# A change to a kernel

A Trainium2 kernel in raw Bass. Each change is traced through the code before it is run; then its result is given, and at the end why.

## The inputs

From the reference program:

~~~python
kernel_name = 'mk_adaln_ffn_d1_seqx_r4_f74301'
_drawn_inputs = setup_inputs
def setup_inputs(seed: int=0):
    np.random.seed(seed)
    _w = jnp.asarray
    def _rec_inputs():
        import jax
        import jax.numpy as jnp
        _rk = jax.random.key(seed)
        x = -1.394e-06 + 0.9999 * jax.random.normal(jax.random.fold_in(_rk, 1), (16, 256, 512), jnp.float32)
        _lenS = 256 - jax.random.randint(jax.random.fold_in(_rk, 7), (16,), 0, max(1, 256 // 4) + 1, jnp.int32)
        _lenS2 = 256 - jax.random.randint(jax.random.fold_in(_rk, 8), (16,), 0, max(1, 256 // 4) + 1, jnp.int32)
        cond_2048 = -0.00499425 + 1.0058 * jax.random.normal(jax.random.fold_in(_rk, 11), (16, 512), jnp.float32)
        return (x, cond_2048)
    x, cond_2048 = _rec_inputs()
    def _L0_cond_setup():
        import jax, jax.numpy as jnp
        import numpy as np
        B, T, D = (16, 128, 512)
        key = jax.random.key(seed)
        k0, k1, k2, k3 = jax.random.split(key, 4)
        scale = 1.0 / np.sqrt(D)
        return {'initial_state': jax.random.normal(k0, (B, D), jnp.float32), 'inputs': jax.random.normal(k1, (B, T, D), jnp.float32), 'W_ih': jax.random.normal(k2, (D, 3 * D), jnp.float32) * scale, 'W_hh': jax.random.normal(k3, (D, 3 * D), jnp.float32) * scale, 'b_ih': jnp.zeros((3 * D,), jnp.float32), 'b_hh': jnp.zeros((3 * D,), jnp.float32)}
    _L0_cond_all = _L0_cond_setup()
    _L0_cond_in = {k: v for k, v in _L0_cond_all.items() if k in ('W_ih', 'W_hh', 'b_ih', 'b_hh')}
    del _L0_cond_all
    def _L0_ffn_setup():
        import jax, jax.numpy as jnp
        import numpy as np
        IN_F, OUT_F = (512, 512)
        N_EXPERTS, RANK, TOP_K = (8, 128, 2)
        key = jax.random.key(seed)
        k_x, k_r, k_a, k_b = jax.random.split(key, 4)
        hidden_states = jax.random.normal(k_x, (4, 1024, IN_F), dtype=jnp.float32)
        router_w = jax.random.normal(k_r, (IN_F, N_EXPERTS), dtype=jnp.float32) * IN_F ** (-0.5)
        Wa = jax.random.normal(k_a, (N_EXPERTS, IN_F, RANK), dtype=jnp.float32) * IN_F ** (-0.5)
        Wb = jax.random.normal(k_b, (N_EXPERTS, RANK, OUT_F), dtype=jnp.float32) * RANK ** (-0.5)
        return {'hidden_states': hidden_states, 'router_w': router_w, 'Wa': Wa, 'Wb': Wb}
    _L0_ffn_all = _L0_ffn_setup()
    _L0_ffn_in = {k: v for k, v in _L0_ffn_all.items() if k in ('router_w', 'Wa', 'Wb')}
    del _L0_ffn_all
    return {'x': x, 'cond_2048': cond_2048, 'L0_cond_W_ih': _L0_cond_in['W_ih'], 'L0_cond_W_hh': _L0_cond_in['W_hh'], 'L0_cond_b_ih': _L0_cond_in['b_ih'], 'L0_cond_b_hh': _L0_cond_in['b_hh'], 'L0_ffn_router_w': _L0_ffn_in['router_w'], 'L0_ffn_Wa': _L0_ffn_in['Wa'], 'L0_ffn_Wb': _L0_ffn_in['Wb']}
def setup_inputs(seed=0):
    import zlib
    import numpy as np
    out = dict(_drawn_inputs(seed))
    spreads = {'L0_cond_b_ih': (0.0, 0.1), 'L0_cond_b_hh': (0.0, 0.1)}
    factors = {}
    for name, (base, spread) in spreads.items():
        noise = np.random.default_rng([zlib.crc32(name.encode()), seed]).standard_normal(out[name].shape)
        drawn = base * np.exp(spread * noise) if base else spread * noise
        out[name] = jnp.asarray(drawn.astype(out[name].dtype))
    for name, factor in factors.items():
        out[name] = (out[name] * factor).astype(out[name].dtype)
    return out
~~~

## The kernel

This version passes the check below. Parts that the changes do not touch are left out, as marked.

~~~python
from contextlib import ExitStack
import concourse.bass as bass
from concourse import mybir
F32 = mybir.dt.float32
F16 = mybir.dt.float16
BF16 = mybir.dt.bfloat16
U32 = mybir.dt.uint32
ALU = mybir.AluOpType
ACT = mybir.ActivationFunctionType
P = 128
PART_SCALE = 128.0
PROD_SCALE = PART_SCALE * PART_SCALE
TERMS = ((0, 0), (0, 1), (1, 0))
NORM_FLOOR = 1e-12
def wait(eng, sem, value):
    if isinstance(value, int) and value <= 0:
        return
    eng.wait_ge(sem, value)
def gru_moe_kernel(nc, x, cond, W_ih, W_hh, b_ih, b_hh, router_w, Wa, Wb, out):
    B, T, D = x.shape
    NE, _, R = Wa.shape
    K = D // P
    S = P // B
    NB = T // S
    G = 3 * P
    assert B * 2 == 32 and R == P and D == K * P and K == 4 and NE == S == 8
    x_blocks = x.rearrange("b (n t) d -> n t b d", t=S)
    x_parts = x.rearrange("b (n r q) (j c) -> n j q b r c", q=2, r=S // 2, j=K)
    out_blocks = out.rearrange("b (n t) d -> n t b d", t=S)
    with ExitStack() as ctx:
        def sb(name, shape, dt=F32):
            return ctx.enter_context(nc.sbuf_tensor(name, shape, dt))
        def ps(name, shape):
            return ctx.enter_context(nc.psum_tensor(name, shape, F32))
        def sem(name):
            return ctx.enter_context(nc.semaphore(name))
        whh32 = sb("whh32", [P, K, 3, K, P])
        wih32 = sb("wih32", [P, K, 3, K, P])
        wa32 = wih32[:, :, :, :, :].rearrange("p k g j c -> p (k g j c)")[:, 0:K * NE * R].rearrange(
            "p (k e r) -> p k e r", k=K, e=NE)
        wb32 = whh32[:, :, :, :, :].rearrange("p k g j c -> p (k g j c)")[:, 0:NE * D].rearrange(
# ... lines 42 to 67 stand in the diff
        nn = sb("nn", [P, P])
        u = sb("u", [P, P])
        zt = sb("zt", [P, K, 32])
        ut = sb("ut", [P, K, 32])
        v = sb("v", [P, K, B])
        hf = sb("hf", [P, 2, K, P], F16)
        sq = sb("sq", [P, K * P])
        sq2 = sb("sq2", [P, 2 * P])
        sqs = sb("sqs", [P, P])
        logit = sb("logit", [P, NE])
        ssum = sb("ssum", [P, 1])
        norm = sb("norm", [P, 1])
        normf = sb("normf", [P, 1])
        rnorm = sb("rnorm", [P, 1])
        top = sb("top", [P, 8])
        top_at = sb("top_at", [P, 8], U32)
        top_no = sb("top_no", [P, 8])
        gap = sb("gap", [P, 2])
        wt = sb("wt", [P, 2])
        wts = sb("wts", [P, 2])
        pick = sb("pick", [P, 2, NE])
        comb = sb("comb", [P, NE])
        y = sb("y", [P, 2, 2, P], F16)
        xres = sb("xres", [P, D])
        acc = sb("acc", [P, D])
        outb = sb("outb", [P, D])
        gates = [ps(f"gates{i}", [P, 4 * P]) for i in range(2)]
# ... lines 95 to 104 stand in the diff
        hi_split = sem("hi_split")
        weights_split = sem("weights_split")
        bias_step = sem("bias_step")
        xin_loaded = sem("xin_loaded")
        cond_turned = sem("cond_turned")
# ... lines 110 to 118 stand in the diff
        n_ready = sem("n_ready")
        z_turned = sem("z_turned")
        v_ready = sem("v_ready")
        u_ready = sem("u_ready")
        u_turned = sem("u_turned")
        hhi_ready = sem("hhi_ready")
        h_ready = sem("h_ready")
        hlo_ready = sem("hlo_ready")
        hfhi_ready = sem("hfhi_ready")
        hflo_ready = sem("hflo_ready")
        sq_step = sem("sq_step")
        logits_done = sem("logits_done")
        ssum_done = sem("ssum_done")
        router_read = sem("router_read")
        top_step = sem("top_step")
        norm_ready = sem("norm_ready")
        rnorm_step = sem("rnorm_step")
        wt_ready = sem("wt_ready")
        comb_step = sem("comb_step")
        y_done = sem("y_done")
        yhi_ready = sem("yhi_ready")
        ylo_ready = sem("ylo_ready")
        o_done = sem("o_done")
# ... lines 142 to 156 stand in the diff
                               [whh[:, p, k, :, g * P:(g + 1) * P] for p in range(2)]))
        split_ih(0)
        for k in range(K):
            split_hh(k)
# ... lines 161 to 173 stand in the diff
            def load_x(blk, n):
                wait(sp, x_turned, n)
                for j in range(K):
                    for q in range(2):
                        p0 = 32 * j + B * q
                        sp.dma_start(xin[p0:p0 + B, :, :], x_parts[blk, j, q]).then_inc(xin_loaded, 16)
            def load_residual(f):
                wait(sp, acc_done, f * NE)
                sp.dma_start(xres[:, :], x_blocks[f]).then_inc(xres_loaded, 16)
            def store(f):
                wait(sp, acc_done, (f + 1) * NE)
                sp.dma_start(out_blocks[f], outb[:, :]).then_inc(out_sent, 16)
            ih_rows = W_ih.rearrange("(j k c) n -> k j c n", j=K, k=K)
            def load_ih(k):
# ... lines 188 to 217 stand in the diff
                for j in range(K):
# ... lines 219 to 251 stand in the diff
                wait(pool, h_ready, (f + 1) * S + 1)
                h = hist[:, :, :, :].rearrange("p k s b -> p (k s b)")
                nc.gpsimd.tensor_tensor(sq[:, :], h, h, ALU.mult).then_inc(sq_step, 1)
                wait(pool, sq_step, f * SQ_STEPS + 1)
                nc.gpsimd.tensor_tensor(sq2[:, :], sq[:, 0:2 * P], sq[:, 2 * P:4 * P], ALU.add).then_inc(sq_step, 1)
                wait(pool, sq_step, f * SQ_STEPS + 2)
                wait(pool, ssum_done, f)
                nc.gpsimd.tensor_tensor(sqs[:, :], sq2[:, 0:P], sq2[:, P:2 * P], ALU.add).then_inc(sq_step, 1)
            def root(f):
                wait(pool, router_read, 2 * (f + 1))
                nc.gpsimd.tensor_tensor(norm[:, :], ssum[:, :], half_pow[:, :], ALU.pow).then_inc(norm_ready, 1)
            with pool.Fori(1, NB + 1) as i:
                square(i - 1)
                root(i - 1)
        @block.scalar
        def _(act):
            for k in range(K):
                act.dma_start(whh32[:, k, :, :, :].rearrange("p g j c -> p (g j c)"),
# ... lines 270 to 288 stand in the diff
                nc.scalar.activation(hf[:, 0, :, :], hist[:, :, :, :].rearrange("p k s b -> p k (s b)"),
                                     ACT.Copy).then_inc(hfhi_ready, 1)
            def split_y(m, e):
                wait(act, y_done, m + 1)
                wait(act, o_done, m - 1 if e else m)
                nc.scalar.activation(y[:, e % 2, 0, :], ybank[e % 2][:, 0:P], ACT.Copy,
                                     scale=1 / PART_SCALE).then_inc(yhi_ready, 1)
            def weigh(f):
                wait(act, rnorm_step, (f + 1) * RN_STEPS)
                wait(act, top_step, (f + 1) * TOP_STEPS)
                nc.scalar.activation(wt[:, :], gap[:, :], ACT.Sigmoid, scale=rnorm[:, :]).then_inc(wt_ready, 1)
            def block_of(i, gru=True, ffn=True):
                for s in range(S):
                    if s == 0 and ffn:
# ... lines 303 to 310 stand in the diff
                    if ffn:
                        if s <= 6:
                            split_y((i - 1) * NE + s, s)
                        if s == 1:
                            weigh(i - 1)
                        if s == 6:
                            split_y((i - 1) * NE + 7, 7)
            def split_weights(n):
                loaded, count, src, (hi, _) = SPLITS[n]
                wait(act, loaded, count)
                nc.scalar.activation(hi, src, ACT.Copy, scale=PART_SCALE).then_inc(hi_split, 1)
            for n in range(N_GRU_SPLITS):
# ... lines 323 to 328 stand in the diff
            block_of(NB, gru=False)
        @block.vector
        def _(dve):
            def turn_x(n):
# ... lines 333 to 359 stand in the diff
                uTq = ut[:, :, B * q:B * q + B]
                nc.vector.tensor_tensor(st[:, q1, 0, :, B * q1:B * q1 + B], uTq, v[:, :, :],
                                        ALU.add).then_inc(hhi_ready, 1)
                if s == 0 and ffn:
                    wait(dve, hfhi_ready, i)
                    wait(dve, hflo_ready, i)
                    wait(dve, sq_step, (i - 1) * SQ_STEPS + 1)
                nc.vector.tensor_tensor(hist[:, :, s, :], uTq, v[:, :, :], ALU.add).then_inc(h_ready, 1)
                wait(dve, h_ready, n + 2)
                nc.vector.tensor_tensor(st[:, q1, 1, :, B * q1:B * q1 + B], hist[:, :, s, :],
                                        st[:, q1, 0, :, B * q1:B * q1 + B], ALU.subtract).then_inc(hlo_ready, 1)
            def split_states(f):
                wait(dve, hfhi_ready, f + 1)
                nc.vector.tensor_tensor(hf[:, 1, :, :], hist[:, :, :, :].rearrange("p k s b -> p k (s b)"),
                                        hf[:, 0, :, :], ALU.subtract).then_inc(hflo_ready, 1)
            def split_y(m, e):
                wait(dve, yhi_ready, m + 1)
                nc.vector.scalar_tensor_tensor(out=y[:, e % 2, 1, :], in0=ybank[e % 2][:, 0:P],
                                               scalar=1 / PART_SCALE, in1=y[:, e % 2, 0, :],
                                               op0=ALU.mult, op1=ALU.subtract).then_inc(ylo_ready, 1)
            def rank_experts(f):
# ... lines 381 to 388 left out
                nc.vector.tensor_tensor(gap[:, 0:1], top[:, 0:1], top[:, 1:2], ALU.subtract).then_inc(top_step, 1)
                nc.vector.tensor_tensor(gap[:, 1:2], top[:, 1:2], top[:, 0:1], ALU.subtract).then_inc(top_step, 1)
# ... lines 391 to 393 left out
            def invert_norm(f):
                r0 = f * RN_STEPS
                wait(dve, norm_ready, f + 1)
                nc.vector.tensor_scalar(normf[:, :], norm[:, :], NORM_FLOOR * PART_SCALE, PART_SCALE,
                                        ALU.max, ALU.mult).then_inc(rnorm_step, 1)
                wait(dve, rnorm_step, r0 + 1)
                nc.vector.reciprocal(rnorm[:, :], normf[:, :]).then_inc(rnorm_step, 1)
            def combine(f):
                c0 = f * COMB_STEPS
                wait(dve, wt_ready, f + 1)
                nc.vector.tensor_scalar(wts[:, :], wt[:, :], 1 / PROD_SCALE, None, ALU.mult).then_inc(comb_step, 1)
                wait(dve, top_step, (f + 1) * TOP_STEPS)
                wait(dve, comb_step, c0 + 1)
                for t in range(2):
                    nc.vector.tensor_scalar(pick[:, t, :], expert_no[:, :], top_no[:, t:t + 1], wts[:, t:t + 1],
                                            ALU.is_equal, ALU.mult).then_inc(comb_step, 1)
                wait(dve, comb_step, c0 + 3)
                nc.vector.tensor_tensor(comb[:, :], pick[:, 0, :], pick[:, 1, :], ALU.add).then_inc(comb_step, 1)
            def add_expert(f, e):
                m = f * NE + e
                bank = obank[e % 2]
                wait(dve, o_done, m + 1)
                if e == 0:
                    wait(dve, comb_step, (f + 1) * COMB_STEPS)
                    wait(dve, xres_loaded, 16 * (f + 1))
                if e == NE - 1:
                    wait(dve, out_sent, 16 * f)
                wait(dve, acc_done, m)
                nc.vector.scalar_tensor_tensor(out=(outb if e == NE - 1 else acc)[:, :], in0=bank[:, :],
                                               scalar=comb[:, e:e + 1], in1=(xres if e == 0 else acc)[:, :],
                                               op0=ALU.mult, op1=ALU.add).then_inc(acc_done, 1)
            def block_of(i, gru=True, ffn=True):
                f = i - 1
                for s in range(S):
                    if s == 0 and ffn:
# ... lines 429 to 438 stand in the diff
                    if ffn:
                        if s <= 6:
                            split_y(f * NE + s, s)
                        if s == 6:
                            split_y(f * NE + 7, 7)
                        if s == 0:
                            rank_experts(f)
                        if s == 1:
                            invert_norm(f)
                            combine(f)
                        if s >= 1:
                            add_expert(f, s - 1)
                        if s == 7:
# ... lines 452 to 468 stand in the diff
                dve.wait_ge(cond_turned, 1)
# ... lines 470 to 476 stand in the diff
                                        ALU.subtract).then_inc(hlo_ready, 1)
            def split_weights(n):
                _, _, src, (hi, lo) = SPLITS[n]
                wait(dve, hi_split, n + 1)
                nc.vector.scalar_tensor_tensor(out=lo, in0=src, scalar=PART_SCALE, in1=hi, op0=ALU.mult,
                                               op1=ALU.subtract).then_inc(weights_split, 1)
            for n in range(N_GRU_SPLITS):
                if n == BIAS_AT:
                    prepare_biases()
                if n == STATE_AT:
                    prepare_state()
                split_weights(n)
                if n == X_AFTER - 2:
# ... lines 490 to 518 stand in the diff
                    if pw == 0:
# ... lines 520 to 526 stand in the diff
            def logits(f):
                wait(pe, hfhi_ready, f + 1)
                wait(pe, hflo_ready, f + 1)
                wait(pe, router_read, 2 * f)
                n = 0
                for k in range(K):
                    for ph, pw in TERMS:
                        mm = nc.tensor.matmul(rbank[:, 0:NE], hf[:, ph, k, :], rw[:, pw, k, :], start=(n == 0),
                                              stop=(n == 3 * K - 1), skip_group_check=True)
                        n += 1
                mm.then_inc(logits_done, 1)
            def sum_squares(f):
                wait(pe, sq_step, (f + 1) * SQ_STEPS)
                nc.tensor.matmul(rbank[:, NE:NE + 1], sqs[:, :], ones[:, :], start=False, stop=True,
                                 skip_group_check=True).then_inc(ssum_done, 1)
            def expert_down(f, e):
# ... lines 543 to 545 left out
                for k in range(K):
                    for ph, pw in TERMS:
                        mm = nc.tensor.matmul(ybank[e % 2][:, 0:P], wa[:, pw, k, e, :], hf[:, ph, k, :],
                                              start=(n == 0), stop=(n == 3 * K - 1))
                        n += 1
                mm.then_inc(y_done, 1)
            def expert_up(f, e):
                m = f * NE + e
                bank = obank[e % 2]
                wait(pe, ylo_ready, m + 1)
                wait(pe, acc_done, m - 1 if e else m)
                for n, (ph, pw) in enumerate(TERMS):
                    mm = nc.tensor.matmul(bank[:, :], y[:, e % 2, ph, :], wb[:, pw, e, :], start=(n == 0),
                                          stop=(n == 2))
                mm.then_inc(o_done, 1)
            def block_of(i, gru=True, ffn=True):
                f = i - 1
                for s in range(S):
# ... lines 564 to 569 stand in the diff
                        if s <= 6:
                            expert_down(f, s)
                        if s == 6:
# ... lines 573 to 580 stand in the diff
                        if 1 <= s <= 6:
# ... lines 582 to 593 stand in the diff
                block_of(i)
            block_of(NB, gru=False)
_INS = ['x', 'cond_2048', 'L0_cond_W_ih', 'L0_cond_W_hh', 'L0_cond_b_ih', 'L0_cond_b_hh', 'L0_ffn_router_w',
        'L0_ffn_Wa', 'L0_ffn_Wb']
def kernel(**inputs):
    import numpy as np
    import concourse.bacc as bacc
    from concourse.bass_utils import run_bass_kernel_spmd
    nc = bacc.Bacc("TRN2", target_bir_lowering=False, num_devices=1)
    arrays, args = {}, []
    for name in _INS:
        a = np.ascontiguousarray(inputs[name])
        arrays[f"in_{name}"] = a
        args.append(nc.dram_tensor(f"in_{name}", a.shape, mybir.dt.from_np(a.dtype), kind="ExternalInput").ap())
    shape = inputs['x'].shape
    args.append(nc.dram_tensor("out_0", shape, F32, kind="ExternalOutput").ap())
    gru_moe_kernel(nc, *args)
    return run_bass_kernel_spmd(nc, [arrays], core_ids=[0]).results[0]["out_0"]
~~~

## The check

Each version is built for the chip and then run in the instruction-level simulator with its race detector on. The run must end, and the outputs must be finite and agree with the reference within bounds. A version can fail by a data race, a semaphore race, a deadlock, NaN or inf, wrong values, a read of memory that it has not written, or a refusal by the build. The simulator fills memory that was never written with NaN and refuses most reads of bytes that still belong to an earlier tile.

## Change 1, to the kernel above

~~~diff
--- before.py
+++ after.py
@@ -42,26 +42,32 @@
             "p (e n) -> p e n", e=NE)
         rw32 = sb("rw32", [P, K, NE])
         whh = sb("whh", [P, 2, K, K, G], F16)
-        wih = sb("wih", [P, 2, K, K, G], F16)
+        wih = sb("wih", [P, 2, K, 3, D], F16)
         wa = sb("wa", [P, 2, K, NE, R], F16)
         wb = sb("wb", [P, 2, NE, D], F16)
         rw = sb("rw", [P, 2, K, NE], F16)
-        bias32 = sb("bias32", [2 * K * 4, P])
-        bias_rest = sb("bias_rest", [2 * K * 4, 2, P])
-        bias_part = sb("bias_part", [2 * K * 4, 3, P], BF16)
-        bias_rows = sb("bias_rows", [P, 4 * P], BF16)
-        bias_sel = sb("bias_sel", [P, K, 32], BF16)
+        bias_ih = sb("bias_ih", [P, 3, D])
+        bias_hh = sb("bias_hh", [P, 2, D])
+        bias_in = sb("bias_in", [P, 3, D])
+        bias_hn = sb("bias_hn", [P, P])
+        ident = sb("ident", [P, P], F16)
         ones = sb("ones", [P, 1])
         half_pow = sb("half_pow", [P, 1])
         expert_no = sb("expert_no", [P, NE])
         cond_sb = sb("cond_sb", [P, P])
         cond_t = sb("cond_t", [P, K, 32])
         xin = sb("xin", [P, S // 2, P])
-        xt = sb("xt", [P, S // 2, K, 32])
-        xp = sb("xp", [P, 2, S // 2, K, 32], F16)
+        xt = sb("xt", [P, K, S // 2, 32])
+        xp = sb("xp", [P, 2, K, P], F16)
+        gi_n = sb("gi_n", [P, D])
+        gi_t = sb("gi_t", [P, D])
+        gi_p = sb("gi_p", [P, K, 2, 2, P], F16)
+        seed = sb("seed", [P, 2, S // 2, G], F16)
+        in_nat = sb("in_nat", [P, S // 2, P])
         st = sb("st", [P, 2, 2, K, 32], F16)
         hist = sb("hist", [P, K, S, B])
-        rz = sb("rz", [P, 2 * P])
+        rr = sb("rr", [P, P])
+        zz = sb("zz", [P, P])
         omz = sb("omz", [P, P])
         rhn = sb("rhn", [P, P])
         npre = sb("npre", [P, P])
@@ -95,10 +101,10 @@
         ybank = [ps(f"ybank{i}", [P, 4 * P]) for i in range(2)]
         obank = [ps(f"obank{i}", [P, 4 * P]) for i in range(2)]
         rbank = ps("rbank", [P, 4 * P])
+        gibank = ps("gibank", [P, 4 * P])
         consts_ready = sem("consts_ready")
         cond_loaded = sem("cond_loaded")
         bias_loaded = sem("bias_loaded")
-        bias_placed = sem("bias_placed")
         whh_loaded = [sem(f"whh{k}_loaded") for k in range(K)]
         wih_loaded = [sem(f"wih{k}_loaded") for k in range(K)]
         wa_loaded, wb_loaded, rw_loaded = sem("wa_loaded"), sem("wb_loaded"), sem("rw_loaded")
@@ -110,9 +116,16 @@
         x_turned = sem("x_turned")
         xhi_ready = sem("xhi_ready")
         xlo_ready = sem("xlo_ready")
-        xpart_done = sem("xpart_done")
+        gi_done = sem("gi_done")
+        gi_biased = sem("gi_biased")
+        gi_hi_ready = sem("gi_hi_ready")
+        gi_lo_ready = sem("gi_lo_ready")
+        seed_placed = [sem(f"seed{r}_placed") for r in range(4)]
+        in_placed = [sem(f"in{r}_placed") for r in range(4)]
+        seeds_done = sem("seeds_done")
         gates_done = sem("gates_done")
-        rz_ready = sem("rz_ready")
+        r_ready = sem("r_ready")
+        z_ready = sem("z_ready")
         omz_ready = sem("omz_ready")
         rhn_ready = sem("rhn_ready")
         npre_ready = sem("npre_ready")
@@ -142,15 +155,15 @@
         acc_done = sem("acc_done")
         xres_loaded = sem("xres_loaded")
         out_sent = sem("out_sent")
-        N_CONST = 8
+        N_CONST = 6
         SQ_STEPS, TOP_STEPS, RN_STEPS, COMB_STEPS = 3, 5, 2, 4
         N_XIN = 16 * 2 * K
+        N_PLACE = 16 * K
         SPLITS = []
         def split_ih(k):
             for g in range(3):
-                r0 = (g + 1) % 3 * P
-                SPLITS.append((wih_loaded[k], 16, wih32[:, k, g, :, :],
-                               [wih[:, p, k, :, r0:r0 + P] for p in range(2)]))
+                SPLITS.append((wih_loaded[k], 16, wih32[:, k, g, :, :].rearrange("p j c -> p (j c)"),
+                               [wih[:, p, k, g, :] for p in range(2)]))
         def split_hh(k):
             for g in range(3):
                 SPLITS.append((whh_loaded[k], 16, whh32[:, k, g, :, :],
@@ -161,13 +174,17 @@
         for k in range(1, K):
             split_ih(k)
         N_GRU_SPLITS = len(SPLITS)
-        BIAS_AT, STATE_AT, X_AFTER = 6, N_GRU_SPLITS - 8, N_GRU_SPLITS - 4
+        STATE_AT, X_AFTER, BIAS_AT = N_GRU_SPLITS - 8, N_GRU_SPLITS - 6, N_GRU_SPLITS - 3
         SPLITS.append((rw_loaded, 16 * K, rw32[:, :, :], [rw[:, p, :, :] for p in range(2)]))
         for e in range(0, NE, 2):
             SPLITS.append((wb_loaded, 16, wb32[:, e:e + 2, :], [wb[:, p, e:e + 2, :] for p in range(2)]))
         for k in range(K):
             SPLITS.append((wa_loaded, 16 * K * K, wa32[:, k, :, :], [wa[:, p, k, :, :] for p in range(2)]))
         LATE_SPLITS = [[N_GRU_SPLITS + n for n in ns] for ns in ([], [0], [1], [2], [3, 4], [5, 6], [7, 8], [])]
+        PER_GATE = K * len(TERMS)
+        GI_GATES = (2, 0, 1)
+        GI_WORK = ((1, 6, 12), (1, 12, 16), (1, 16, 20), (1, 20, 24), (1, 24, 30), (1, 30, 36), (2, 0, 2), (2, 2, 6))
+        SEED_WORK = {0: 1, 3: 2, 5: 3, 7: 4}
         block = ctx.enter_context(nc.Block())
         @block.sync
         def _(sp):
@@ -188,30 +205,47 @@
                 sp.dma_start(wih32[:, k, :, :, :].rearrange("p g j c -> p (g j c)"), ih_rows[k]
                              ).then_inc(wih_loaded[k], 16)
             load_ih(0)
+            load_ih(1)
             wait(sp, consts_ready, 1)
-            for row, b, gs in ((0, b_ih, ((0, 1), (1, 2), (2, 0))), (1, b_hh, ((0, 1), (1, 2), (2, 3)))):
-                for g, region in gs:
-                    r0 = row * 4 * K + region
-                    sp.dma_start(bias32[r0:r0 + 4 * (K - 1) + 1:4, :],
-                                 b[g * D:(g + 1) * D].rearrange("(j c) -> j c", c=P)).then_inc(bias_loaded, 16)
-            load_ih(1)
-            wait(sp, consts_ready, 2)
             for j in range(K):
                 sp.dma_start(cond_sb[32 * j:32 * j + B, :], cond[:, j * P:(j + 1) * P]).then_inc(cond_loaded, 16)
             load_ih(2)
             load_x(0, 0)
             load_ih(3)
-            wait(sp, bias_step, 5)
-            wait(sp, consts_ready, 3)
-            for n in range(3):
-                for row in range(2):
-                    r0, s0 = 2 * n + row, row * 4 * K
-                    sp.dma_start(bias_rows[r0:r0 + 6 * (K - 1) + 1:6, :],
-                                 bias_part[s0:s0 + 4 * K, n, :]).then_inc(bias_placed, 16)
+            sp.dma_start(bias_ih[:, :, :].rearrange("p g n -> p (g n)"), b_ih.partition_broadcast(P)
+                         ).then_inc(bias_loaded, 16)
+            sp.dma_start(bias_hh[:, :, :].rearrange("p g n -> p (g n)"), b_hh[0:2 * D].partition_broadcast(P)
+                         ).then_inc(bias_loaded, 16)
+            for j in range(K):
+                c0 = 2 * D + j * P
+                sp.dma_start(bias_hn[32 * j:32 * j + 32, :], b_hh[c0:c0 + P].partition_broadcast(32)
+                             ).then_inc(bias_loaded, 16)
             for k in range(K):
                 sp.dma_start(rw32[:, k, :], router_w.rearrange("(j k c) e -> k j c e", j=K, k=K)[k]
                              ).then_inc(rw_loaded, 16)
             load_x(1, 1)
+            def place_n(b, r):
+                if isinstance(b, int) and b == 0:
+                    wait(sp, gi_biased, 1)
+                else:
+                    wait(sp, npre_ready, (b - 1) * S + 2 * r + 2)
+                for j in range(K):
+                    sp.dma_start(in_nat[32 * j:32 * j + 32, r, :], gi_n[32 * r:32 * r + 32, j * P:(j + 1) * P]
+                                 ).then_inc(in_placed[r], 16)
+            def place_seed(b, r):
+                if r == 0:
+                    wait(sp, gi_lo_ready, 2 * (b + 1))
+                else:
+                    wait(sp, seeds_done, (b - 1) * (S // 2) + r + 1)
+                for j in range(K):
+                    sp.dma_start(seed[32 * j:32 * j + 32, :, r, 0:2 * P],
+                                 gi_p[32 * r:32 * r + 32, j, :, :, :].rearrange("p t g c -> p t (g c)")
+                                 ).then_inc(seed_placed[r], 16)
+            for r in range(4):
+                place_n(0, r)
+            for r in range(4):
+                place_seed(0, r)
+            load_x(2, 2)
             wait(sp, weights_split, N_GRU_SPLITS)
             sp.dma_start(wb32, Wb.rearrange("e r n -> r e n")).then_inc(wb_loaded, 16)
             for k in range(K):
@@ -219,33 +253,40 @@
                     d0 = j * P + k * 32
                     sp.dma_start(wa32[32 * j:32 * j + 32, k, :, :],
                                  Wa[:, d0:d0 + 32, :].rearrange("e p r -> p e r")).then_inc(wa_loaded, 16)
-            with sp.Fori(1, NB - 1) as i:
-                load_x(i + 1, i + 1)
-                load_residual(i - 1)
-                store(i - 1)
-            load_x(0, NB)
-            load_residual(NB - 2)
-            store(NB - 2)
+            def block_of(i, later, ffn=True):
+                if ffn:
+                    load_residual(i - 1)
+                for r in range(2):
+                    place_n(i + 1, r)
+                for r in range(4):
+                    place_seed(i + 1, r)
+                for r in range(2, 4):
+                    place_n(i + 1, r)
+                load_x(later, i + 3)
+                if ffn:
+                    store(i - 1)
+            block_of(0, 3, ffn=False)
+            with sp.Fori(1, NB - 3) as i:
+                block_of(i, i + 3)
+            for i in range(NB - 3, NB):
+                block_of(i, 0)
             load_residual(NB - 1)
             store(NB - 1)
             wait(sp, out_sent, 16 * NB)
+            for r in range(4):
+                wait(sp, in_placed[r], N_PLACE * (NB + 1))
+                wait(sp, seed_placed[r], N_PLACE * (NB + 1))
+            wait(sp, xin_loaded, N_XIN * (NB + 3))
         @block.gpsimd
         def _(pool):
-            nc.gpsimd.memset(bias32[:, :], 0.0).then_inc(consts_ready, 1)
             nc.gpsimd.memset(cond_sb[:, :], 0.0).then_inc(consts_ready, 1)
-            nc.gpsimd.memset(bias_rows[:, :], 0.0).then_inc(consts_ready, 1)
-            nc.gpsimd.memset(bias_sel[:, :, :], PROD_SCALE).then_inc(consts_ready, 1)
             nc.gpsimd.memset(st[:, :, :, :, :], 0.0).then_inc(consts_ready, 1)
+            nc.gpsimd.memset(ident[:, :], 0.0).then_inc(consts_ready, 1)
             nc.gpsimd.memset(ones[:, :], 1.0).then_inc(consts_ready, 1)
             nc.gpsimd.memset(half_pow[:, :], 0.5).then_inc(consts_ready, 1)
-            pool.wait_ge(consts_ready, 7)
-            nc.gpsimd.affine_select(out=bias_sel[:, :, :], in_=bias_sel[:, :, :], compare_op=ALU.is_ge, fill=0.0,
-                                    base=0, pattern=[[-6, K], [0, 32]], channel_multiplier=1
-                                    ).then_inc(consts_ready, 1)
-            pool.wait_ge(consts_ready, 8)
-            nc.gpsimd.affine_select(out=bias_sel[:, :, :], in_=bias_sel[:, :, :], compare_op=ALU.is_ge, fill=0.0,
-                                    base=5, pattern=[[6, K], [0, 32]], channel_multiplier=-1
-                                    ).then_inc(consts_ready, 1)
+            pool.wait_ge(consts_ready, 3)
+            nc.gpsimd.affine_select(out=ident[:, :], in_=ident[:, :], compare_op=ALU.not_equal, fill=PART_SCALE,
+                                    base=0, pattern=[[-1, P]], channel_multiplier=1).then_inc(consts_ready, 1)
             nc.gpsimd.iota(expert_no[:, :], pattern=[[1, NE]], base=0, channel_multiplier=0,
                            allow_small_or_imprecise_dtypes=True).then_inc(consts_ready, 1)
             def square(f):
@@ -270,19 +311,26 @@
                               W_hh.rearrange("(j k c) n -> k j c n", j=K, k=K)[k]).then_inc(whh_loaded[k], 16)
             def split_x(n):
                 wait(act, x_turned, n + 1)
-                wait(act, xpart_done, n * S // 2)
-                nc.scalar.activation(xp[:, 0].rearrange("p r k c -> p (r k c)"),
-                                     xt[:, :, :, :].rearrange("p r k c -> p (r k c)"), ACT.Copy,
+                wait(act, gi_done, 3 * n)
+                nc.scalar.activation(xp[:, 0, :, :].rearrange("p k c -> p (k c)"),
+                                     xt[:, :, :, :].rearrange("p k r c -> p (k r c)"), ACT.Copy,
                                      scale=PART_SCALE).then_inc(xhi_ready, 1)
             def gru_step(n, s):
                 g = gates[s // 2 % 2]
                 wait(act, gates_done, n + 1)
-                nc.scalar.activation(rz[:, :], g[:, P:3 * P], ACT.Sigmoid, scale=1 / PROD_SCALE).then_inc(rz_ready, 1)
-                wait(act, rz_ready, n + 1)
-                nc.scalar.activation(omz[:, :], rz[:, P:2 * P], ACT.Copy, scale=-PART_SCALE,
-                                     bias=PART_SCALE).then_inc(omz_ready, 1)
+                nc.scalar.activation(rr[:, :], g[:, 0:P], ACT.Sigmoid, scale=1 / PROD_SCALE).then_inc(r_ready, 1)
+                wait(act, rhn_ready, n + 1)
+                nc.scalar.activation(zz[:, :], g[:, P:2 * P], ACT.Sigmoid, scale=1 / PROD_SCALE).then_inc(z_ready, 1)
+                nc.scalar.activation(omz[:, :], g[:, P:2 * P], ACT.Sigmoid, scale=-1 / PROD_SCALE
+                                     ).then_inc(omz_ready, 1)
                 wait(act, npre_ready, n + 1)
                 nc.scalar.activation(nn[:, :], npre[:, :], ACT.Tanh, scale=1 / PROD_SCALE).then_inc(n_ready, 1)
+            def split_gates(b, c):
+                wait(act, gi_biased, 3 * b + c + 1)
+                for r in range(4):
+                    wait(act, seed_placed[r], N_PLACE * b)
+                nc.scalar.activation(gi_p[:, :, 0, c - 1, :], gi_t[:, :].rearrange("p (j c) -> p j c", c=P), ACT.Copy,
+                                     scale=1 / PART_SCALE).then_inc(gi_hi_ready, 1)
             def split_states(f):
                 wait(act, h_ready, (f + 1) * S + 1)
                 wait(act, y_done, f * NE)
@@ -303,8 +351,11 @@
                         split_states(i - 1)
                     if gru:
                         gru_step(i * S + s, s)
+                        if s == 3:
+                            split_gates(i + 1, 1)
                         if s == 5:
-                            split_x(i + 1)
+                            split_gates(i + 1, 2)
+                            split_x(i + 2)
                     if not ffn:
                         for n in LATE_SPLITS[s]:
                             split_weights(n)
@@ -323,6 +374,9 @@
                 split_weights(n)
                 if n == X_AFTER:
                     split_x(0)
+            split_gates(0, 1)
+            split_gates(0, 2)
+            split_x(1)
             block_of(0, ffn=False)
             with act.Fori(1, NB) as i:
                 block_of(i)
@@ -333,27 +387,46 @@
                 wait(dve, xin_loaded, N_XIN * (n + 1))
                 wait(dve, xhi_ready, n)
                 wait(dve, xlo_ready, n)
-                nc.vector.transpose(xt[:, :, :, :].rearrange("p r k c -> p (r k c)"),
-                                    xin[:, :, :].rearrange("p r c -> p (r c)")).then_inc(x_turned, 1)
+                nc.vector.transpose(xt[:, :, :, :].rearrange("p k r c -> p r k c"),
+                                    xin[:, :, :].rearrange("p r (k c) -> p r k c", c=32)).then_inc(x_turned, 1)
             def split_x(n):
                 wait(dve, xhi_ready, n + 1)
-                nc.vector.scalar_tensor_tensor(out=xp[:, 1].rearrange("p r k c -> p (r k c)"),
-                                               in0=xt[:, :, :, :].rearrange("p r k c -> p (r k c)"),
-                                               scalar=PART_SCALE, in1=xp[:, 0].rearrange("p r k c -> p (r k c)"),
+                nc.vector.scalar_tensor_tensor(out=xp[:, 1, :, :].rearrange("p k c -> p (k c)"),
+                                               in0=xt[:, :, :, :].rearrange("p k r c -> p (k r c)"),
+                                               scalar=PART_SCALE, in1=xp[:, 0, :, :].rearrange("p k c -> p (k c)"),
                                                op0=ALU.mult, op1=ALU.subtract).then_inc(xlo_ready, 1)
+            def bias_gate(b, c):
+                wait(dve, gi_done, 3 * b + c + 1)
+                if c == 0:
+                    for r in range(4):
+                        wait(dve, in_placed[r], N_PLACE * b)
+                else:
+                    wait(dve, gi_lo_ready, 2 * b + c - 1)
+                nc.vector.tensor_tensor(gi_t[:, :] if c else gi_n[:, :], gibank[:, :], bias_in[:, GI_GATES[c], :],
+                                        ALU.add).then_inc(gi_biased, 1)
+            def split_gates(b, c):
+                wait(dve, gi_hi_ready, 2 * b + c)
+                nc.vector.scalar_tensor_tensor(out=gi_p[:, :, 1, c - 1, :],
+                                               in0=gi_t[:, :].rearrange("p (j c) -> p j c", c=P),
+                                               scalar=1 / PART_SCALE, in1=gi_p[:, :, 0, c - 1, :],
+                                               op0=ALU.mult, op1=ALU.subtract).then_inc(gi_lo_ready, 1)
             def gru_step(n, s, i, ffn):
                 g = gates[s // 2 % 2]
                 q, q1 = s % 2, (s + 1) % 2
-                wait(dve, rz_ready, n + 1)
-                nc.vector.tensor_tensor(rhn[:, :], rz[:, 0:P], g[:, 3 * P:4 * P], ALU.mult).then_inc(rhn_ready, 1)
+                if q == 0:
+                    wait(dve, in_placed[s // 2], N_PLACE * (i + 1))
+                wait(dve, r_ready, n + 1)
+                nc.vector.tensor_tensor(rhn[:, :], rr[:, :], g[:, 2 * P:3 * P], ALU.mult).then_inc(rhn_ready, 1)
                 wait(dve, rhn_ready, n + 1)
-                nc.vector.tensor_tensor(npre[:, :], rhn[:, :], g[:, 0:P], ALU.add).then_inc(npre_ready, 1)
-                nc.vector.transpose(zt[:, :, :].rearrange("p k c -> p (k c)"), rz[:, P:2 * P]).then_inc(z_turned, 1)
+                nc.vector.tensor_tensor(npre[:, :], rhn[:, :], in_nat[:, s // 2, :], ALU.add).then_inc(npre_ready, 1)
+                wait(dve, z_ready, n + 1)
+                nc.vector.transpose(zt[:, :, :].rearrange("p k c -> p (k c)"), zz[:, :]).then_inc(z_turned, 1)
+                wait(dve, n_ready, n + 1)
+                nc.vector.scalar_tensor_tensor(out=u[:, :], in0=omz[:, :], scalar=PART_SCALE, in1=nn[:, :],
+                                               op0=ALU.mult, op1=ALU.mult).then_inc(u_ready, 1)
                 wait(dve, z_turned, n + 1)
                 nc.vector.tensor_tensor(v[:, :, :], zt[:, :, B * q:B * q + B], hist[:, :, (s - 1) % S, :],
                                         ALU.mult).then_inc(v_ready, 1)
-                wait(dve, n_ready, n + 1)
-                nc.vector.tensor_tensor(u[:, :], omz[:, :], nn[:, :], ALU.mult).then_inc(u_ready, 1)
                 wait(dve, u_ready, n + 1)
                 nc.vector.transpose(ut[:, :, :].rearrange("p k c -> p (k c)"), u[:, :]).then_inc(u_turned, 1)
                 wait(dve, u_turned, n + 1)
@@ -429,10 +502,17 @@
                         split_states(f)
                     if gru:
                         gru_step(i * S + s, s, i, ffn)
+                        if s == 0:
+                            bias_gate(i + 1, 0)
+                        if s == 3:
+                            bias_gate(i + 1, 1)
+                            split_gates(i + 1, 1)
                         if s == 4:
-                            turn_x(i + 1)
+                            turn_x(i + 2)
                         if s == 5:
-                            split_x(i + 1)
+                            bias_gate(i + 1, 2)
+                            split_gates(i + 1, 2)
+                            split_x(i + 2)
                     if not ffn:
                         for n in LATE_SPLITS[s]:
                             split_weights(n)
@@ -452,17 +532,18 @@
                             add_expert(f, 7)
             def prepare_biases():
                 dve.wait_ge(bias_loaded, 16 * 6)
-                nc.vector.tensor_copy(bias_part[:, 0, :], bias32[:, :]).then_inc(bias_step, 1)
-                dve.wait_ge(bias_step, 1)
-                nc.vector.tensor_tensor(bias_rest[:, 0, :], bias32[:, :], bias_part[:, 0, :], ALU.subtract
+                nc.vector.tensor_tensor(bias_ih[:, 0:2, :], bias_ih[:, 0:2, :], bias_hh[:, :, :], ALU.add
                                         ).then_inc(bias_step, 1)
-                dve.wait_ge(bias_step, 2)
-                nc.vector.tensor_copy(bias_part[:, 1, :], bias_rest[:, 0, :]).then_inc(bias_step, 1)
-                dve.wait_ge(bias_step, 3)
-                nc.vector.tensor_tensor(bias_rest[:, 1, :], bias_rest[:, 0, :], bias_part[:, 1, :], ALU.subtract
+                for r in range(4):
+                    nc.vector.tensor_scalar(seed[:, 0, r, 2 * P:3 * P], bias_hn[:, :], PART_SCALE, None, ALU.mult
+                                            ).then_inc(bias_step, 1)
+                dve.wait_ge(bias_step, 5)
+                nc.vector.tensor_scalar(bias_in[:, :, :], bias_ih[:, :, :], PROD_SCALE, None, ALU.mult
                                         ).then_inc(bias_step, 1)
-                dve.wait_ge(bias_step, 4)
-                nc.vector.tensor_copy(bias_part[:, 2, :], bias_rest[:, 1, :]).then_inc(bias_step, 1)
+                for r in range(4):
+                    nc.vector.scalar_tensor_tensor(out=seed[:, 1, r, 2 * P:3 * P], in0=bias_hn[:, :],
+                                                   scalar=PART_SCALE, in1=seed[:, 0, r, 2 * P:3 * P],
+                                                   op0=ALU.mult, op1=ALU.subtract).then_inc(bias_step, 1)
             def prepare_state():
                 dve.wait_ge(cond_loaded, 16 * K)
                 nc.vector.transpose(cond_t[:, :, :].rearrange("p k c -> p (k c)"), cond_sb[:, :]).then_inc(cond_turned, 1)
@@ -470,7 +551,7 @@
                 nc.vector.tensor_scalar(hist[:, :, S - 1, :], cond_t[:, :, 0:B], PART_SCALE, None, ALU.mult
                                         ).then_inc(h_ready, 1)
                 dve.wait_ge(h_ready, 1)
-                dve.wait_ge(consts_ready, 5)
+                dve.wait_ge(consts_ready, 2)
                 nc.vector.tensor_copy(st[:, 0, 0, :, 0:B], hist[:, :, S - 1, :]).then_inc(hhi_ready, 1)
                 dve.wait_ge(hhi_ready, 1)
                 nc.vector.tensor_tensor(st[:, 0, 1, :, 0:B], hist[:, :, S - 1, :], st[:, 0, 0, :, 0:B],
@@ -490,29 +571,38 @@
                     turn_x(0)
                 if n == X_AFTER:
                     split_x(0)
+            dve.wait_ge(bias_step, 10)
+            for c in range(3):
+                bias_gate(0, c)
+                if c:
+                    split_gates(0, c)
+            turn_x(1)
+            split_x(1)
             block_of(0, ffn=False)
             with dve.Fori(1, NB) as i:
                 block_of(i)
             block_of(NB, gru=False)
         @block.tensor
         def _(pe):
-            def x_half(pair, half, blk):
-                g = gates[pair % 2]
-                if half == 0:
-                    if pair % (S // 2) == 0:
-                        wait(pe, xhi_ready, blk + 1)
-                        wait(pe, xlo_ready, blk + 1)
-                    nc.tensor.matmul(g[:, :], bias_sel[:, :, :].rearrange("p j c -> p (j c)"), bias_rows[:, :],
-                                     start=True, stop=False, skip_group_check=True)
-                r = pair % (S // 2)
-                for k in range(2 * half, 2 * half + 2):
-                    for ph, pw in TERMS:
-                        for j in range(K):
-                            mm = nc.tensor.matmul(g[32 * j:32 * j + 32, 0:G], xp[:, ph, r, k, :],
-                                                  wih[:, pw, k, j, :], start=False, stop=False,
-                                                  skip_group_check=True)
-                if half == 1:
-                    mm.then_inc(xpart_done, 1)
+            def inputs_part(b, m0, m1):
+                for m in range(m0, m1):
+                    c, k, t = m // PER_GATE, m % PER_GATE // len(TERMS), m % len(TERMS)
+                    ph, pw = TERMS[t]
+                    if m == 0:
+                        wait(pe, xhi_ready, b + 1)
+                        wait(pe, xlo_ready, b + 1)
+                    if m % PER_GATE == 0:
+                        wait(pe, gi_biased, 3 * b + c)
+                    mm = nc.tensor.matmul(gibank[:, :], xp[:, ph, k, :], wih[:, pw, k, GI_GATES[c], :],
+                                          start=(m % PER_GATE == 0), stop=((m + 1) % PER_GATE == 0))
+                    if (m + 1) % PER_GATE == 0:
+                        mm.then_inc(gi_done, 1)
+            def start_pair(b, r):
+                wait(pe, seed_placed[r], N_PLACE * (b + 1))
+                for part in range(2):
+                    mm = nc.tensor.matmul(gates[r % 2][:, 0:G], ident[:, :], seed[:, part, r, :], start=(part == 0),
+                                          stop=False, skip_group_check=True)
+                mm.then_inc(seeds_done, 1)
             def state_part(n, s):
                 g = gates[s // 2 % 2]
                 for ph, pw in TERMS:
@@ -520,7 +610,7 @@
                         wait(pe, (hhi_ready, hlo_ready)[ph], n + 1)
                     for k in range(K):
                         for j in range(K):
-                            mm = nc.tensor.matmul(g[32 * j:32 * j + 32, P:4 * P], st[:, s % 2, ph, k, :],
+                            mm = nc.tensor.matmul(g[32 * j:32 * j + 32, 0:G], st[:, s % 2, ph, k, :],
                                                   whh[:, pw, k, j, :], start=False, stop=True,
                                                   skip_group_check=True)
                 mm.then_inc(gates_done, 1)
@@ -564,6 +654,9 @@
                     n = i * S + s
                     if gru:
                         state_part(n, s)
+                    if gru:
+                        ahead, m0, m1 = GI_WORK[s]
+                        inputs_part(i + ahead, 0 if s == 0 and not ffn else m0, m1)
                     if ffn:
                         if s == 0:
                             logits(f)
@@ -573,8 +666,8 @@
                             expert_down(f, 7)
                         if s == 7:
                             expert_up(f, 6)
-                    if gru:
-                        x_half(s // 2 + 1, s % 2, i + 1)
+                    if gru and s in SEED_WORK:
+                        start_pair(i + SEED_WORK[s] // 4, SEED_WORK[s] % 4)
                     if ffn:
                         if s == 0:
                             sum_squares(f)
@@ -582,12 +675,11 @@
                             expert_up(f, s - 1)
                         if s == 7:
                             expert_up(f, 7)
-            pe.wait_ge(consts_ready, N_CONST + 2)
-            pe.wait_ge(bias_placed, 16 * 6)
-            pe.wait_ge(weights_split, N_GRU_SPLITS - 3)
-            x_half(0, 0, 0)
+            pe.wait_ge(consts_ready, N_CONST + 1)
             pe.wait_ge(weights_split, N_GRU_SPLITS)
-            x_half(0, 1, 0)
+            inputs_part(0, 0, 3 * PER_GATE)
+            pe.wait_ge(bias_step, 10)
+            start_pair(0, 0)
             block_of(0, ffn=False)
             pe.wait_ge(weights_split, len(SPLITS))
             with pe.Fori(1, NB) as i:
~~~

### Trace

1. The diff in order.
 - Buffers: `wih` is reshaped. `bias_ih/hh/in/hn`, `ident`, `gi_n`, `gi_t`, `gi_p`, `seed` and `in_nat` arrive. `xt` becomes (k, r, c), `xp` becomes [P,2,K,128], `rz` splits into `rr` and `zz`. PSUM gains `gibank`.
 - Semaphores: `gi_done`, `gi_biased`, `gi_hi/lo_ready`, `seed_placed[4]`, `in_placed[4]`, `seeds_done`, `r_ready`, `z_ready`.
 - Constants: N_CONST 6, N_PLACE 64, BIAS_AT, STATE_AT, X_AFTER, GI_WORK, SEED_WORK.
 - SP: bias broadcasts, `place_n`, `place_seed`, x loaded three blocks ahead.
 - Pool: fewer memsets, `ident` select.
 - ACT: `split_x`, `gru_step`, `split_gates`.
 - DVE: `turn_x`, `bias_gate`, `split_gates`, gate arithmetic, `prepare_biases`.
 - PE: `inputs_part`, `start_pair`, `state_part` on columns 0:G.

2. Space. Gates 2, ybank 2, obank 2, rbank 1 and gibank 1 make 8 PSUM banks, exactly the number on the chip. Each new tile is one 2 KiB bank. SBUF gains about 30 KB per partition over weight tiles of about 131 KB; with the other buffers that makes about 193 KB, which fits in about 208 KiB.

3. Indices. `xin[32j+16q+b, r, 32k+c]` holds t=2r+q, d=128j+32k+c. The block transpose writes `xt[32j+c, k, r, 16q+b]`, so `xp[:, ph, k, :]` has columns m=32r+16q+b. `ih_rows[k]` puts row (j,k,c) on partition (j,c), so contraction matches and `gibank` partition 32r+m' holds 512 gate columns. `in_nat[32j.., r]` takes `gi_n[32r.., jP:]`; `seed[32j.., t, r, (g c)]` takes `gi_p[32r.., j, t, g, c]`. GI_GATES (2,0,1) sends c=1 to gate 0 (r), c=2 to gate 1 (z). `split_hh` puts r, z, n at 0, P, 2P, as `state_part` and the readers now expect.

4. Scales. x·128 times W·128 is 16384; the bias is times PROD_SCALE. `gi_p` divides by 128 into fp16 hi and lo; `ident` has 128 on its diagonal (`not_equal` keeps 0 elsewhere). The hn seed is b·128, again times 128. `omz`=sigmoid(-z), times 128 in `u`, replaces 128(1-z). All agree.

5. Accumulation. Does `start_pair` leave bits right? Part 0 has start=True over 128 partitions and 0:G, part 1 adds, then `state_part` adds on the same columns. By the Trainium skill's PSUM page the first matmul clears the bank's bits and sets the written columns. For q=0 the other 16 state columns are zero, as memset in `st`. Values hold.

6. Bank reuse. s=0 starts r=1 on bank 1, last used by steps 6 and 7; `state_part` at s=0 has waited for `hhi_ready`, behind `u`, behind `nn`, behind `zz` and `omz` on ACT. s=3 starts bank 0 after steps 0,1; s=5 bank 1 after steps 2,3; s=7 bank 0 after steps 4,5. Do ACT and DVE read one bank together? ACT reads r, DVE waits `r_ready` and reads hn, ACT waits `rhn_ready` before z. Separated.

7. `gibank`. c=0 ends at m=12, s=0; DVE `bias_gate(i+1,0)` waits 3(i+1)+1. PE at s=1, m=12 waits `gi_biased` 3(i+1)+1. m=24 at s=4 waits for the bias at s=3; m=36 ends at s=5. At s=6, block i+2 m=0 waits `gi_biased` 3i+6 and `xhi_ready` i+3, supplied at s=5. Block 0 runs 0:12 at s=0 since nothing was begun for block 1; block 1 resumes block 2 at m=6, which block 0 left at 6. The last trip leaves an unread group open on NB+1.

8. x pipeline. `turn_x(i+2)` at s=4 needs load index i+2, issued at the end of SP's previous block (index 2 in the prologue). `load_x(.., i+3)` waits `x_turned` i+3. `split_x(i+2)` waits `gi_done` 3i+6, reached at s=5. NB=32: the Fori covers i=1..28, loading up to block 31; three dummy loads follow. Total 35, matching the final wait.

9. `place_n(i+1,r)` waits only `npre_ready` 8i+2r+2. Is `gi_n` written by then? DVE issues `gru_step(8i)`, `bias_gate(i+1,0)`, then step 8i+1, whose `npre` makes 8i+2. The skill gives VectorE a strict FIFO with each op's pipe drained before the next unheld write, so that increment stands behind the bias write. The same value says that `in_nat[r]` has been read by both its steps. Overwriting `gi_n` waits on all four `in_placed` at 64(i+1); the last of those needs `npre` 8i, already past. No cycle.

10. `place_seed`. r=0 waits `gi_lo_ready` 2(b+1); slot 0's prior reader, `start_pair(b-1,0)`, comes before `state_part` of step 0 in block b-1, whose `gates_done` is behind that count. r≥1 waits `seeds_done` 4(b-1)+r+1, exactly `start_pair(b-1,r)`. ACT waits on `seed_placed` 64b before rewriting `gi_p`. Each count has only one generation in flight. At i=0, place_seed(1,3) needs 4: pairs 0 (prologue), 1, 2, 3 by s=5.

11. Prologue. DVE at n=21 waits `bias_loaded` 96: 2+4 DMAs, issued before SP's first blocking wait, `load_x(1,1)`. `bias_step` runs 1, 5, 6, 10, and seed lo parts read after 5. Pool counts: cond_sb 1, st 2, ident 3, ones, half_pow, select 6, iota 7, equal to N_CONST+1. DVE's wait of 2 covers `st`. `place_n(0)` waits `gi_biased` 1; `split_gates(0,1)` waits 2 and DVE has issued that bias. `load_x(2,2)` needs `turn_x(1)`, which depends on nothing later on SP.

12. DVE reordering. `v` now follows `u`, and `v_ready` is unwaited. The `u` transpose follows `v` and `u_turned` is awaited before `v` is read, so an op and a wait lie between. `omz` is read after `n_ready`, whose ACT op follows it in a strict FIFO.

13. Operands. `turn_x` now gives the transpose four-dimensional views with 32 contiguous elements innermost; shapes agree at [128,4,4,32]. `bias_gate` has one PSUM input. The DMAs keep partitions in dim 0. No printed line forbids these; the Trainium skill does not say how many dims the transpose takes.

14. The riskiest new access is the `gi_n` read by `place_n`, closed by DVE order before `npre_ready` 8i+2. The strided transpose view is the residual build risk. No fault was found, so the forecast is that the check passes.

Verdict before the run: it passes the check (chance of passing: 83 in 100).

### Result

The version passed the check.

## Why change 1 passed

A near version failed with a data race:

~~~text
RaceCondition: Single-core race (core 0)
WRITE(gi_t) without proper synchronization with prior op READ(gi_t) which is DVE instruction #43, but this WRITE is only synchronized with DVE instructions through #42.
Prior Instruction I-969 : DVE TensorScalarPtr wait:S[gi_hi_ready]>=1 out=[dt.float16@gi_p_set+256:[[2048, 128], [512, 4], [1, 128]]] in=[dt.float32@gi_t_set:[[512, 128], [1, 512]], 0.0078125, dt.float16@gi_p_set:[[2048, 128], [512, 4], [1, 128]]] op0=AluOpType.mult reverse0=False op1=AluOpType.subtract reverse1=False apply_transpose=False is_tensor_scalar_addr=False is_scalar_tensor_tensor=True is_tensor_tensor_scan=False negate_second_output=False  update:S[gi_lo_ready]++1
[cut]
~~~

From that version to this one:

~~~diff
--- before.py
+++ after.py
@@ -401,4 +401,6 @@
                     for r in range(4):
                         wait(dve, in_placed[r], N_PLACE * b)
+                else:
+                    wait(dve, gi_lo_ready, 2 * b + c - 1)
                 nc.vector.tensor_tensor(gi_t[:, :] if c else gi_n[:, :], gibank[:, :], bias_in[:, GI_GATES[c], :],
                                         ALU.add).then_inc(gi_biased, 1)
~~~

The most fragile point is `gi_t`. One buffer carries gate c=1 and then c=2, and both its writer (`bias_gate`) and its last reader (the DVE `split_gates`) run on the Vector engine. `wait(dve, gi_lo_ready, 2 * b + c - 1)` protects it.

In the prologue, `bias_gate(0, 1)` waits for 0. `split_gates(0, 1)` reads `gi_t` and raises `gi_lo_ready` to 1. `bias_gate(0, 2)` waits for 1 before overwriting. For b=1 the waits are 2 and 3, so each overwrite follows the preceding residual read. ACT's read is covered too, because that residual op itself waits for `gi_hi_ready`.

The near version lacks this `else` wait. Its message names a prior READ(gi_t) with `S[gi_hi_ready]>=1` and output `gi_p_set+256`: the residual half of `split_gates(0, 1)`. The unprinted writer is likely `bias_gate(0, 2)`. It is ordered only through DVE #42, while the read is #43; `gi_done` comes from PE and does not prove #43 complete.

The deciding rule comes from the message: issue order on DVE does not order this write after the read; an awaited completion does. The Trainium skill's VectorE page says the DRAIN is no data-visibility fence, but measures read-after-write, not this write-after-read. The near version's effect on a chip is not run.

The trace in hindsight. The forecast was right, but no step tests the reuse of `gi_t`, where the near version broke. Step 10 uses `gi_lo_ready` only for `place_seed`.

Step 9, "each op's pipe drained before the next unheld write", is false: the VectorE page calls DRAIN a start-to-start gap and no visibility fence. For `gi_n` the code supplies more: before raising `npre_ready` to 8i+2, step 8i+1 waits for `rhn_ready` 8i+2, whose DVE producer follows `bias_gate(i+1, 0)`.

Step 11, "SP's first blocking wait, `load_x(1,1)`", is false: `wait(sp, consts_ready, 1)` precedes the bias loads. Pool's first memset satisfies it.

The run settles the build doubt in step 13 over the strided transpose.

To carry over. When a change passes several values in turn through one scratch buffer on VectorE, find the last reader before each overwrite and require a wait that proves that reader complete, even when reader and writer share the engine (there an explicit drain serves too).
